# A change to a kernel

A Trainium2 kernel in raw Bass. Each change is traced through the code before it is run; then its result is given, and at the end why.

## The inputs

From the reference program:

~~~python
kernel_name = 'mk_cond_seq_d2_seqx_r4_d025d2'
~~~

The reference program's inputs, by name, type and shape:

~~~text
x: float32 [32, 256, 256]
itok_B_34_63: int32 [32]
fside_Bx16xSxS_0: float32 [32, 16, 256, 256]
condB_safetyscore: float32 [32]
mask_Bx1xSxS_bk0: bool [32, 1, 256, 256]
L0_cond_W_ada: float32 [256, 512]
L0_cond_b_ada: float32 [512]
L0_cond_Wq: float32 [256, 256]
L0_cond_bq: float32 [256]
L0_cond_Wk: float32 [256, 256]
L0_cond_bk: float32 [256]
L0_cond_Wv: float32 [256, 256]
L0_cond_bv: float32 [256]
L0_cond_Wo: float32 [256, 256]
L0_cond_bo: float32 [256]
L0_cond_W1: float32 [256, 1024]
L0_cond_b1: float32 [1024]
L0_cond_W2: float32 [1024, 256]
L0_cond_b2: float32 [256]
L0_cond_g2: float32 [256]
L0_cond_beta2: float32 [256]
L1_cond_U: float32 [256, 32]
L1_cond_V: float32 [256, 32]
L1_cond_safety_bias: float32 [256]
L1_cond_gate_w1: float32 [64, 256]
L1_cond_gate_b1: float32 [64]
L1_cond_gate_w2: float32 [1, 64]
L1_cond_gate_b2: float32 [1]
L1_cond_resp_w: float32 [256, 32]
L1_cond_resp_b: float32 [256]
~~~

## The kernel

This version passes the check below. Parts that the changes do not touch are left out, as marked.

~~~python
from contextlib import ExitStack
import numpy as np
import concourse.bass as bass
from concourse import mybir
F32 = mybir.dt.float32
F32R = mybir.dt.float32r
BF16 = mybir.dt.bfloat16
I32 = mybir.dt.int32
U8 = mybir.dt.uint8
ALU = mybir.AluOpType
ACT = mybir.ActivationFunctionType
P = 128
B, S, D = 32, 256, 256
H, HD = 16, 16
F = 1024
R = 32
GW = 64
QT = S // P
DC = D // P
FC = F // P
HG = 4
NG = H // HG
CH = 8
RING = 4
VW = 32
# ... lines 26 to 40 left out
def f32(a):
    return a.bitcast(F32)
class Batch:
    def __init__(self, off, i=None):
        self.par = off % 2
        self.half = off // 2 if i is None else i + off // 2
        self.n = off if i is None else 2 * i + off
        self.off, self.i = off, i
    def plus(self, k):
        return Batch(self.off + k, self.i)
# ... lines 51 to 54 left out
def run_batches(eng, first, loop_from, loop_to, last, body):
    for b in range(first, loop_from):
        body(Batch(b), b)
    with eng.Fori(0, (loop_to - loop_from) // 2) as i:
        for off in range(2):
            body(Batch(loop_from + off, i), None)
    for b in range(loop_to, last):
        body(Batch(b), b)
def attention_block_kernel(nc, x, itok, fside, score, mask, W_ada, b_ada, Wq, bq, Wk, bk, Wv, bv, Wo, bo,
                           W1, b1, W2, b2, g2, beta2, U, V, safety_bias, gate_w1T, gate_b1, gate_w2T, gate_b2,
                           resp_wT, resp_b, freqs, out):
    with ExitStack() as ctx:
        def sb(name, shape, dt=F32):
            return ctx.enter_context(nc.sbuf_tensor(name, shape, dt))
        def sem(name):
            return ctx.enter_context(nc.semaphore(name))
        x2_d = nc.dram_tensor("x2_d", (B, S, D), F32, kind="Internal").ap()
        wq = sb("wq", [P, DC, D]); wqp = sb("wqp", [P, DC, D]); wkp = sb("wkp", [P, DC, D]); wk = sb("wk", [P, DC, D]); wv = sb("wv", [P, DC, D]); wo = sb("wo", [P, DC, D])
        w1 = sb("w1", [P, DC, F]); w2 = sb("w2", [P, FC, D]); wada = sb("wada", [P, 2, 2 * D])
# ... lines 74 to 76 left out
        ident = sb("ident", [P, P]); later = sb("later", [P, R, R]); expo = sb("expo", [P, 2, 2])
# ... lines 78 to 83 left out
        uv = sb("uv", [P, 2, DC, R]); ucol = sb("ucol", [P, 2, DC]); gsb = sb("gsb", [P, 2, R]); gii = sb("gii", [P, 2])
        nrm = sb("nrm", [P, 2]); nrme = sb("nrme", [P, 2]); rnrm = sb("rnrm", [P, 2]); qcol = sb("qcol", [P, 2, DC]); gprod = sb("gprod", [P, 2, DC, R]); coef = sb("coef", [P, 2, R])
        respT = sb("respT", [R, D]); gram = sb("gram", [R, R]); t1 = sb("t1", [R, D]); t2 = sb("t2", [R, D]); uoT = sb("uoT", [R, D]); resp_m = sb("resp_m", [P, DC, D])
# ... lines 87 to 99 left out
        vt_at = nc.sbuf_base - 4 * 2 * QT * H * VW
        mk = sb("mk", [P, 2, QT, S], U8); maskv = sb("maskv", [P, QT, S])
        nmax = sb("nmax", [P, 2, H, QT])
        pv_sb = sb("pv_sb", [P, 2, NG, S]); rec = sb("rec", [P, QT, H]); ctxn = sb("ctxn", [P, QT, D]); ctxT = sb("ctxT", [P, DC, S]); x2s = sb("x2s", [P, 2, QT, D])
        def lay(name, shape, at):
            return nc.alloc_sbuf_tensor_at(name, shape, F32R, offset=at)[:]
        w1s = [lay("w1_high", [P, DC, F], ring_at), lay("w1_rest", [P, DC, F], ring_at + 4 * DC * F)]
        w2s_at = ring_at + 4 * 2 * DC * F
# ... lines 108 to 114 stand in the diff
        place = [0, 0]
        def carve(*shape):
            n = int(np.prod(shape))
            i = 0 if place[0] + n <= regions[0].shape[1] else 1
            a = regions[i][:, place[i]:place[i] + n]
            place[i] += n
# ... lines 121 to 134 stand in the diff
        pooled = sb("pooled", [P, DC]); h1 = sb("h1", [P, GW]); h1w = sb("h1w", [P, GW]); zsum = sb("zsum", [P, 1]); gth = sb("gth", [P, 1]); strg = sb("strg", [P, 2])
        st6b = sb("st6b", [P, QT, 6]); mvb = sb("mvb", [P, 2, QT, 2]); vpeb = sb("vpeb", [P, QT]); rstdb = sb("rstdb", [P, QT]); mnegb = sb("mnegb", [P, QT]); nmrb = sb("nmrb", [P, QT])
        bank = [ctx.enter_context(nc.psum_tensor(f"bank{i}", [P, 512], F32)) for i in range(8)]
        def tiles2(i):
            return bank[i][:].rearrange("p (a s) -> p a s", a=2)
        score_ps = [tiles2(r) for r in range(HG)]
# ... lines 141 to 144 left out
        s_load = sem("s_load"); s_load_ada = sem("s_load_ada"); s_load_att = sem("s_load_att"); s_load_t = sem("s_load_t"); s_load_q = sem("s_load_q"); s_load_k = sem("s_load_k"); s_load_qkb = sem("s_load_qkb"); s_perm = sem("s_perm"); s_bqk = sem("s_bqk"); s_const = sem("s_const"); s_dve0 = sem("s_dve0"); s_red = sem("s_red"); s_sin = sem("s_sin"); s_emb = sem("s_emb")
        s_act0 = sem("s_act0"); s_adaps = sem("s_adaps");
        s_gcol = sem("s_gcol"); s_gram = sem("s_gram"); s_gii = sem("s_gii"); s_gnrm = sem("s_gnrm"); s_gp = sem("s_gp"); s_grec = sem("s_grec"); s_gcoef = sem("s_gcoef"); s_gprod = sem("s_gprod"); s_gupd = sem("s_gupd"); s_gself = sem("s_gself")
        s_rm = sem("s_rm"); s_rmc = sem("s_rmc")
        s_x = [sem("s_x0"), sem("s_x1")]; s_mk = [sem("s_mk0"), sem("s_mk1")]; s_bias = [sem(f"s_bias{i}") for i in range(RING)]
        s_x2st = [sem("s_x2st0"), sem("s_x2st1")]
        s_maskv = sem("s_maskv"); s_masked = sem("s_masked"); s_pool = sem("s_pool"); s_rstd = sem("s_rstd")
        s_stats6 = sem("s_stats6"); s_stats = sem("s_stats"); s_reduced = sem("s_reduced"); s_ptd = sem("s_ptd"); s_xT = sem("s_xT")
        s_qev = sem("s_qev"); s_kev = sem("s_kev"); s_v = sem("s_v"); s_xres = sem("s_xres"); s_rec = sem("s_rec"); s_ctxn = sem("s_ctxn"); s_x2 = sem("s_x2")
        s_xn = sem("s_xn"); s_exp = sem("s_exp"); s_pta = sem("s_pta"); s_pvc = sem("s_pvc"); s_ctxT = sem("s_ctxT")
        s_qk = sem("s_qk"); s_tp = sem("s_tp"); s_pv = sem("s_pv"); s_xtp = sem("s_xtp"); s_qp = sem("s_qp"); s_kp = sem("s_kp"); s_vp = sem("s_vp"); s_xb = sem("s_xb")
# ... lines 156 to 162 stand in the diff
            return w.rearrange("(c p) n -> p c n", p=P)
        def load_x01(sp, i):
            sp.dma_start(xt[:, i], x[i].rearrange("(t p) d -> p t d", p=P)).then_inc(s_x[i], 16)
# ... lines 166 to 169 left out
        loads_rest = [(dst, src, s_load) for dst, src in [
# ... lines 171 to 187 left out
        def _(sp):
# ... lines 189 to 199 left out
            def load_bias(b, c):
                slot = 2 * b.par + c
                for qt in range(QT):
                    sp.dma_start(ring[:, slot, qt], bias_chunk(b, c, qt)).then_inc(s_bias[slot], 16)
            def load_x(b):
                sp.wait_ge(s_xn, b.n - 1)
                sp.dma_start(xt[:, b.par], x_view(b)).then_inc(s_x[b.par], 16)
            load_mask(Batch(0))
            load_bias(Batch(0), 0)
            load_x01(sp, 1)
            load_mask(Batch(1))
            load_bias(Batch(0), 1)
            load_x(Batch(2))
            load_bias(Batch(1), 0)
            load_bias(Batch(1), 1)
# ... lines 215 to 226 stand in the diff
                if n is None or n >= 2:
                    store_x2(b.plus(-2))
                if n is None or n + 2 < B:
                    sp.wait_ge(s_maskv, b.n + 1)
                    sp.nop(nofuse=True)
                    load_mask(b.plus(2))
                if n is None or n + 2 < B:
# ... lines 234 to 248 stand in the diff
            def body2(b, n):
                if n is None or n + 2 < B:
                    sp.wait_ge(s2_yn, b.n + 1)
                    sp.wait_ge(s2_yb, b.n + 1)
                    load_y(b.plus(2))
# ... lines 254 to 256 left out
            for par in range(2):
                sp.wait_ge(s_out[par], 16 * B // 2)
        @block.gpsimd
        def _(pool):
# ... lines 261 to 270 left out
            def gs_norm(i):
                pool.wait_ge(s_gii, i + 1)
                pool.nop(nofuse=True)
                nc.gpsimd.tensor_tensor(nrm[:], gii[:], expo[:, 1], ALU.pow).then_inc(s_gp, 1)
                pool.wait_ge(s_gp, i + 2)
                pool.nop(nofuse=True)
                nc.gpsimd.tensor_scalar(nrme[:], nrm[:], GS_EPS, 1.0, ALU.add, ALU.mult).then_inc(s_gnrm, 1)
            def gs_update(i):
# ... lines 279 to 286 left out
            def inv_std(b):
# ... lines 288 to 297 left out
            def normalise_x(b):
                pool.wait_ge(s_rstd, b.n + 1)
                if b.i is not None or b.off >= 1:
                    pool.wait_ge(s_xtp, b.n)
                pool.nop(nofuse=True)
                for t in range(QT):
                    ins = nc.gpsimd.tensor_scalar(xn[:, t], xt[:, b.par, t], rstd[:, t:t + 1], nmr[:, t:t + 1], ALU.mult, ALU.add)
                ins.then_inc(s_xn, 1)
            def mask_values(b):
                pool.wait_ge(s_mk[b.par], 16 * b.half + 16)
                if b.i is not None or b.off >= 1:
                    pool.wait_ge(s_masked, 2 * NG * b.n)
                pool.nop(nofuse=True)
                nc.gpsimd.tensor_scalar(maskv[:], mk[:, b.par], MASKED, 1.0, ALU.mult, ALU.mult).then_inc(s_maskv, 1)
                pool.wait_ge(s_maskv, b.n + 1)
            def add_mask(b, g):
                slot, h0 = 2 * b.par + g // 2, (g % 2) * HG
                if g % 2 == 0:
                    pool.wait_ge(s_bias[slot], 32 * b.half + 32)
                for qt in range(QT):
# ... lines 318 to 344 stand in the diff
                    pool.wait_ge(s2_rstd, b.n)
                pool.nop(nofuse=True)
# ... lines 347 to 354 left out
            def add_b2(b):
                pool.wait_ge(s_y[b.par], 16 * b.half + 16)
# ... lines 357 to 368 stand in the diff
            def link(ins):
                chain[0] += 1
# ... lines 371 to 373 left out
            def stats(b):
                dve.wait_ge(s_x[b.par], 16 * b.half + 16)
# ... lines 376 to 437 left out
            def gs_products(b):
# ... lines 439 to 442 left out
                nc.vector.tensor_copy(gii[:], gs_ps[:, :, bass.ds(i, 1)].rearrange("p a r -> p (a r)"))
                ahead = later[:, bass.ds(i, 1)].to_broadcast([P, 2, R])
                nc.vector.scalar_tensor_tensor(gsb[:], gs_ps, -1.0, ahead, ALU.mult, ALU.mult).then_inc(s_gii, 1)
            def gs_reciprocal(i):
                dve.wait_ge(s_gnrm, i + 1)
                nc.vector.reciprocal(rnrm[:], nrme[:]).then_inc(s_grec, 1)
# ... lines 449 to 461 stand in the diff
                    dve.wait_ge(s_qk, NG * b.n + h // HG + 1)
                for qt in range(QT):
                    v = ring[:, slot, qt, h % CH]
                    if h % HG == 0:
                        dve.wait_ge(s_masked, 2 * NG * b.n + 2 * (h // HG) + qt + 1)
                    dve.nop(nofuse=True)
                    nc.vector.tensor_tensor_reduce(out=v, in0=score_ps[h % HG][:, qt], in1=v, scale=-1.0, scalar=ROW_MAX_NEG,
                                                   op0=ALU.add, op1=ALU.min, accum_out=nmax[:, b.par, h, qt:qt + 1]).then_inc(s_reduced, 1)
            def copy_pT(b, h):
                dve.wait_ge(s_tp, H * b.n + h + 1)
                free_pT(dve, b, h)
                nc.vector.tensor_copy(pT[:, h % (2 * HG)], tp_ps[h % 2]).then_inc(s_ptd, 1)
# ... lines 474 to 499 left out
            def normalise_ctx(b, qt):
                dve.wait_ge(s_cn, 2 * b.n + qt + 1)
                heads = nat_ps[:].rearrange("p (h w) -> p h w", w=VW)
                nc.vector.reciprocal(rec[:, qt].unsqueeze(2), heads[:, :, HD:HD + 1]).then_inc(s_rec, 1)
                dve.wait_ge(s_rec, 2 * b.n + qt + 1)
                nc.vector.tensor_tensor(ctxn[:, qt].rearrange("p (h d) -> p h d", d=HD), heads[:, :, 0:HD],
                                        rec[:, qt].unsqueeze(2).to_broadcast([P, H, HD]), ALU.mult).then_inc(s_ctxn, 1)
            def x2_out(b):
                dve.wait_ge(s_o, b.n + 1)
                if b.i is not None or b.off >= 2:
                    dve.wait_ge(s_x2st[b.par], 16 * b.half)
                dve.wait_ge(s_xres, b.n + 1)
                nc.vector.tensor_tensor(x2s[:, b.par], tail_ps, xres[:, b.par], ALU.add).then_inc(s_x2, 1)
# ... lines 513 to 528 left out
            def stats2(b):
                dve.wait_ge(s_y[b.par], 16 * b.half + 16)
# ... lines 531 to 539 left out
                dve.nop(nofuse=True)
# ... lines 541 to 550 stand in the diff
            def body(b, n):
                main = n is None or n < B
                prep = n is None or n + 1 < B
                tail = n is None or n >= 1
                if n is None or n >= 2:
                    x2_out(b.plus(-2))
# ... lines 557 to 565 left out
                if tail:
                    gs_reciprocal(b.plus(-1).n)
                if main:
                    reduces(b, (5, 6, 7))
                    copy_pT(b, 3)
# ... lines 571 to 578 stand in the diff
                if tail:
                    normalise_ctx(b.plus(-1), 0)
                if main:
                    reduce_head(b, 8)
                if tail:
                    normalise_ctx(b.plus(-1), 1)
# ... lines 585 to 592 left out
                if prep:
# ... lines 594 to 596 left out
                if main:
                    reduces(b, (12, 13, 14, 15))
# ... lines 599 to 618 stand in the diff
                    dve.wait_ge(s2_up, 4 * (b.n - 1))
                nc.vector.tensor_tensor(hTs[1][:, b.par], hT, f32(hTs[0][:, b.par]), ALU.subtract).then_inc(s2_hl, 1)
            def gate_pair(b, j):
                dve.wait_ge(s2_th, 4 * b.n + j + 1)
                if j in U_ACT:
                    dve.wait_ge(s2_ua, u_done(True, b, j))
                else:
                    if b.i is not None or b.off >= 1:
                        dve.wait_ge(s2_g, 4 * (b.n - 1) + j + 1)
                    for f in range(2):
                        ins = nc.vector.tensor_scalar(up[:, j, f], tiles2(j)[:, f], b1c[:, 2 * j + f:2 * j + f + 1], None, ALU.add)
                    ins.then_inc(s2_u, 1)
                    dve.wait_ge(s2_u, u_done(False, b, j))
                if b.i is not None or b.off >= 1:
                    dve.wait_ge(s2_gl, 4 * (b.n - 1) + j + 1)
                nc.vector.scalar_tensor_tensor(gT[:, 2 * j:2 * j + 2], th[:, j], 1.0, up[:, j], ALU.add, ALU.mult).then_inc(s2_g, 1)
            def gT_rest(b, j):
                dve.wait_ge(s2_gh, 4 * b.n + j + 1)
                if b.i is not None or b.off >= 2:
                    dve.wait_ge(s2_dn, b.n - 1)
                pair = slice(2 * j, 2 * j + 2)
                nc.vector.tensor_tensor(gTs[1][:, b.par, pair], gT[:, pair], f32(gTs[0][:, b.par, pair]), ALU.subtract).then_inc(s2_gl, 1)
# ... lines 641 to 655 left out
            def strength(b):
# ... lines 657 to 659 left out
                nc.vector.tensor_scalar(strg[:, b.par:b.par + 1], gth[:], 1.0, modh[:, bass.ds(b.n, 1)], ALU.add, ALU.mult).then_inc(s2_str, 1)
            def hidT_rest(b):
# ... lines 662 to 664 left out
                nc.vector.tensor_tensor(hidTs[1], hidT, f32(hidTs[0]), ALU.subtract).then_inc(s2_hidl, 1)
            def rsp_out(b):
# ... lines 667 to 669 left out
                nc.vector.tensor_tensor(rsp[:], tiles2(5), cb[:].unsqueeze(1).to_broadcast([P, QT, D]), ALU.add).then_inc(s2_rs, 1)
            def fin_out(b):
                dve.wait_ge(s2_hid, b.n + 1)
                dve.wait_ge(s2_rs, b.n + 1)
                dve.wait_ge(s2_str, b.n + 1)
# ... lines 675 to 684 stand in the diff
                tail2 = n is None or n >= 2
                if main:
                    gate_pair(b, 0)
                if tail:
# ... lines 689 to 694 stand in the diff
                    gate_pair(b, 1)
                    gT_rest(b, 0)
                    if n is None or n + 1 < B:
                        hT_rest(b.plus(1))
# ... lines 699 to 702 left out
                if main:
                    gate_pair(b, 2)
                    gT_rest(b, 1)
                if tail:
# ... lines 707 to 709 left out
                    fin_out(b.plus(-2))
# ... lines 711 to 717 stand in the diff
                act.dma_start(dst, src).then_inc(s_load_att, 16)
# ... lines 719 to 724 left out
            def exp_head(b, h):
                slot = 2 * b.par + h // CH
                for qt in range(QT):
                    v = ring[:, slot, qt, h % CH]
                    act.wait_ge(s_reduced, 2 * H * b.n + 2 * h + qt + 1)
                    nc.scalar.activation(v, v, ACT.Exp, bias=nmax[:, b.par, h, qt:qt + 1], scale=-1.0).then_inc(s_exp, 1)
            def copy_pT(b, h):
                act.wait_ge(s_tp, H * b.n + h + 1)
                free_pT(act, b, h)
                nc.scalar.activation(pT[:, h % (2 * HG)], tp_ps[h % 2], ACT.Copy).then_inc(s_pta, 1)
            def pv_out(b, g):
                act.wait_ge(s_pv, NG * b.n + g + 1)
                if g == 0 and (b.i is not None or b.off >= 2):
                    act.wait_ge(s_cn, 2 * (b.n - 1))
                nc.scalar.activation(pv_sb[:, b.par, g], pv_ps, ACT.Copy).then_inc(s_pvc, 1)
            def ctxT_out(b):
                act.wait_ge(s_cT, b.n + 1)
                nc.scalar.activation(ctxT[:], tail_ps, ACT.Copy).then_inc(s_ctxT, 1)
            def column(i):
                return uv[:, :, :, bass.ds(i, 1)].rearrange("p a c r -> p a (c r)")
            def gs_column(i):
                nc.scalar.activation(ucol[:], column(i), ACT.Copy).then_inc(s_gcol, 1)
            def gs_coefficients(i):
                act.wait_ge(s_grec, i + 1)
                for a in range(2):
                    nc.scalar.activation(qcol[:, a], ucol[:, a], ACT.Copy, scale=rnrm[:, a:a + 1])
                    ins = nc.scalar.activation(coef[:, a], gsb[:, a], ACT.Copy, scale=rnrm[:, a:a + 1])
                ins.then_inc(s_gcoef, 1)
            def gs_write(i):
                act.wait_ge(s_gupd, i + 1)
                act.nop(nofuse=True)
                nc.scalar.activation(column(i), qcol[:], ACT.Copy).then_inc(s_gself, 1)
            act.wait_ge(s_load_att, 16 * len(loads_att))
            def yn_out(b):
                act.wait_ge(s2_rstd, b.n + 1)
                act.wait_ge(s_y[b.par], 16 * b.half + 16)
                if b.i is not None or b.off >= 1:
                    act.wait_ge(s2_yt, b.n)
# ... lines 763 to 833 stand in the diff
                    act.wait_ge(s2_hl, b.n)
                for c in range(DC):
                    ins = nc.scalar.activation(hT[:, c], tiles2(7)[:, c], ACT.Identity, bias=be2c[:, c:c + 1], scale=g2c[:, c:c + 1])
                ins.then_inc(s2_hf, 1)
                act.wait_ge(s2_hf, b.n + 1)
                if b.i is not None or b.off >= 2:
                    act.wait_ge(s2_up, 4 * (b.n - 1))
                nc.scalar.activation(hTs[0][:, b.par], hT, ACT.Copy).then_inc(s2_hT, 1)
            def tanh_pair(b, j):
                act.wait_ge(s2_up, 4 * b.n + j + 1)
                if b.i is not None or b.off >= 1:
                    act.wait_ge(s2_g, 4 * (b.n - 1) + j + 1)
                for f in range(2):
                    ins = nc.scalar.activation(th[:, j, f], tiles2(j)[:, f], ACT.Tanh, bias=b1t[:, 2 * j + f:2 * j + f + 1], scale=0.5 * GELU_A)
                ins.then_inc(s2_th, 1)
# ... lines 849 to 852 left out
            def gT_high(b, j):
                act.wait_ge(s2_g, 4 * b.n + j + 1)
                if b.i is not None or b.off >= 2:
                    act.wait_ge(s2_dn, b.n - 1)
                pair = slice(2 * j, 2 * j + 2)
                nc.scalar.activation(gTs[0][:, b.par, pair], gT[:, pair], ACT.Copy).then_inc(s2_gh, 1)
            def hidT_out(b):
                act.wait_ge(s2_hidp, b.n + 1)
                if b.i is not None or b.off >= 1:
                    act.wait_ge(s2_r, b.n)
                    act.wait_ge(s2_h1p, b.n)
                    act.wait_ge(s2_hidl, b.n)
                for c in range(DC):
                    ins = nc.scalar.activation(hidT[:, c], tiles2(6)[:, c], ACT.Copy, accum_out=pooled[:, c:c + 1])
                ins.then_inc(s2_hidf, 1)
                act.wait_ge(s2_hidf, b.n + 1)
                nc.scalar.activation(hidTs[0], hidT, ACT.Copy).then_inc(s2_hidT, 1)
            def gate2(b):
                act.wait_ge(s2_zs, b.n + 1)
# ... lines 872 to 883 stand in the diff
                tail2 = n is None or n >= 2
                if main:
# ... lines 886 to 891 stand in the diff
                if main:
                    if n is None or n + 1 < B:
                        hT_out(b.plus(1))
                    tanh_pair(b, 2)
                    gT_high(b, 1)
                    if n is None or n + 2 < B:
                        yn_out(b.plus(2))
                if tail2:
                    gate2(b.plus(-2))
                if main:
                    tanh_pair(b, 3)
# ... lines 903 to 909 stand in the diff
            def ada():
                pe.wait_ge(s_emb, 1)
                pe.wait_ge(s_load_ada, 16 * len(loads_ada))
                for n in range(2 * DC):
                    for c in range(2):
                        ins = mm(bank[5][:, n * B:(n + 1) * B], wada[:, c, n * P:(n + 1) * P], emb[:, c], start=(c == 0), stop=(c == 1))
                ins.then_inc(s_adaps, 1)
            def bias_rows():
                pe.wait_ge(s_perm, 1)
                pe.wait_ge(s_load_qkb, 32)
                mm(bank[6][:, 0:2 * DC], perm[:], bqr[:].rearrange("p t c -> p (t c)"), start=True, stop=True).then_inc(s_bqk, 1)
            def gs_gram(b, n):
# ... lines 922 to 926 left out
                for a in range(2):
                    for c in range(DC):
                        ins = mm(gs_ps[:, a], ucol[:, a, c:c + 1].to_broadcast([P, P]), uv[:, a, c], start=(c == 0), stop=(c == DC - 1))
                ins.then_inc(s_gram, 1)
            def response_matrix(step):
                if step == 0:
# ... lines 933 to 949 stand in the diff
                    pe.wait_ge(s_reduced, 2 * HG * (NG * b.n + g))
# ... lines 951 to 957 left out
                ins.then_inc(s_qk, 1)
            def transposes(b, h):
                slot = 2 * b.par + h // CH
                if b.i is not None or H * b.off + h >= 2:
                    last, bb = (h - 2, b) if h >= 2 else (h - 2 + H, b.plus(-1))
                    if last in ACT_HEADS:
                        pe.wait_ge(s_pta, copied(ACT_HEADS, bb, last))
# ... lines 965 to 971 left out
            def pv(b, g):
# ... lines 973 to 1025 left out
            def ctx_natural(b, qt):
                if qt == 0:
                    pe.wait_ge(s_pvc, NG * b.n + NG)
                else:
                    pe.wait_ge(s_ctxn, 2 * b.n + 1)
                for g in range(NG):
                    ins = nc.tensor.transpose(nat_ps[:, g * P:(g + 1) * P], pv_sb[:, b.par, g, qt * P:(qt + 1) * P], ident[:])
                ins.then_inc(s_cn, 1)
            def ctx_transpose(b, main):
                pe.wait_ge(s_ctxn, 2 * b.n + 2)
                if main:
                    pe.wait_ge(s_pvc, NG * b.n + NG + 1)
                for c in range(DC):
                    for t in range(QT):
                        ins = nc.tensor.transpose(tail_ps[:, c, t * P:(t + 1) * P], ctxn[:, t, c * P:(c + 1) * P], ident[:])
                ins.then_inc(s_cT, 1)
            def project_o(b, main):
                pe.wait_ge(s_ctxT, b.n + 1)
                if main:
                    pe.wait_ge(s_pvc, NG * b.n + NG + 2)
                for t in range(QT):
                    for c in range(DC):
                        ins = mm(tail_ps[:, t], ctxT[:, c, t * P:(t + 1) * P], wo[:, c], start=(c == 0), stop=(c == DC - 1))
                ins.then_inc(s_o, 1)
# ... lines 1050 to 1059 left out
            def y_transpose(b):
# ... lines 1061 to 1067 left out
            def body(b, n):
                main = n is None or n < B
                prep = n is None or n + 1 < B
                tail = n is None or n >= 1
# ... lines 1072 to 1107 left out
                if main:
# ... lines 1109 to 1111 left out
                    pv(b, 1)
                if prep:
                    scores(b.plus(1), 0)
# ... lines 1115 to 1140 stand in the diff
                    if b.i is None and b.off == 0:
                        pe.wait_ge(s2_wl, 1)
                if b.i is not None or b.off >= 1:
                    if j in U_ACT:
                        pe.wait_ge(s2_ua, u_done(True, b.plus(-1), j))
                    else:
                        pe.wait_ge(s2_u, u_done(False, b.plus(-1), j))
# ... lines 1148 to 1153 left out
                ins.then_inc(s2_up, 1)
# ... lines 1155 to 1175 left out
            def gate_h1(b):
                pe.wait_ge(s2_hidf, b.n + 1)
# ... lines 1178 to 1180 left out
            def response(b):
                pe.wait_ge(s2_hidl, b.n + 1)
                if b.i is not None or b.off >= 1:
                    pe.wait_ge(s2_rs, b.n)
                else:
                    pe.wait_ge(s2_ml, 1)
                for t in range(QT):
                    for c in range(DC):
                        for k, (kx, kw) in enumerate(HI_LO):
# ... lines 1190 to 1202 stand in the diff
                    gate_h1(b.plus(-2))
                if tail:
# ... lines 1205 to 1207 left out
                if main:
                    up_pair(b, 2)
                if tail:
                    down(b.plus(-1), 1)
                if main:
# ... lines 1213 to 1219 stand in the diff
    from concourse.bass_utils import run_bass_kernel_spmd as _run
    a = {k: np.asarray(v) for k, v in inputs.items()}
# ... lines 1222 to 1246 left out
~~~

## The check

Each version is built for the chip and then run in the instruction-level simulator with its race detector on. The run must end, and the outputs must be finite and agree with the reference within bounds. A version can fail by a data race, a semaphore race, a deadlock, NaN or inf, wrong values, a read of memory that it has not written, or a refusal by the build. The simulator fills memory that was never written with NaN and refuses most reads of bytes that still belong to an earlier tile. The race detector takes semaphore waits and drains, with what follows from them, as order. Queue order serves between TensorE's matmuls and transposes, except in the row-tile case below; on another engine it does not order a compute instruction's write after an earlier compute instruction's read, whatever the distance. It also counts as data races, when nothing orders them, two engines on one PSUM bank and 32-partition quadrant, reads included; two matmuls from different row tiles of one tiling mode into one bank and quadrant; and two Pool instructions in which different Q7 cores both read or both write the same 16 partitions, the cores being counted from each operand's start partition. A wait on an engine's compute instruction covers its earlier compute instructions. Most reads of SBUF or PSUM bytes last written under another tensor's name are refused, padding included.

## Change 1, to the kernel above

~~~diff
--- before.py
+++ after.py
@@ -108,7 +108,8 @@
         w2s = [lay("w2_high", [P, FC, D], w2s_at), lay("w2_rest", [P, FC, D], w2s_at + 4 * FC * D)]
         gTs_at = w2s_at + 4 * 2 * FC * D
         gTs = [lay("gT_high", [P, 2, FC, S], gTs_at), lay("gT_rest", [P, 2, FC, S], gTs_at + 4 * 2 * FC * S)]
-        hTs = [lay("hT_high", [P, 2, DC, S], vt_at), lay("hT_rest", [P, 2, DC, S], vt_at + 4 * 2 * DC * S)]
+        hT_parts = lay("hT_parts", [P, 2, 2, DC, S], vt_at)
+        hTs = [hT_parts[:, :, k] for k in range(2)]
         hidTs = [lay("hidT_high", [P, DC, S], xt_at), lay("hidT_rest", [P, DC, S], xt_at + 4 * DC * S)]
         resp_ms = [lay("resp_m_high", [P, DC, D], xres_at), lay("resp_m_rest", [P, DC, D], xres_at + 4 * DC * D)]
         regions = [work[:], pT[:].rearrange("p h t s -> p (h t s)")]
@@ -121,14 +122,14 @@
             if len(shape) == 2:
                 return a.rearrange("p (a b) -> p a b", a=shape[0])
             return a.rearrange("p (a b c) -> p a b c", a=shape[0], b=shape[1])
+        th = carve(4, 2, S)
+        hid = carve(2, QT, D)
         y2 = carve(2, QT, D)
         yb = carve(2, QT, D)
         yn = carve(QT, D)
         hT = carve(DC, S)
-        th = carve(4, 2, S)
         up = carve(4, 2, S)
         gT = carve(FC, S)
-        hid = carve(2, QT, D)
         hidT = carve(DC, S)
         rsp = carve(QT, D)
         fin = carve(2, QT, D)
@@ -156,7 +157,7 @@
         s_cn = sem("s_cn"); s_cT = sem("s_cT"); s_o = sem("s_o")
         s_y = [sem("s_y0"), sem("s_y1")]; s_out = [sem("s_out0"), sem("s_out1")]
         s2_six = sem("s2_six"); s2_stats = sem("s2_stats"); s2_pool = sem("s2_pool"); s2_rstd = sem("s2_rstd"); s2_yb = sem("s2_yb"); s2_yn = sem("s2_yn")
-        s2_yt = sem("s2_yt"); s2_hT = sem("s2_hT"); s2_up = sem("s2_up"); s2_th = sem("s2_th"); s2_u = sem("s2_u"); s2_ua = sem("s2_ua"); s2_w = sem("s2_w"); s2_wl = sem("s2_wl"); s2_hf = sem("s2_hf"); s2_hl = sem("s2_hl"); s2_gh = sem("s2_gh"); s2_gl = sem("s2_gl"); s2_hidf = sem("s2_hidf"); s2_hidl = sem("s2_hidl"); s2_m = sem("s2_m"); s2_ml = sem("s2_ml"); s2_g = sem("s2_g"); s2_dn = sem("s2_dn")
+        s2_yt = sem("s2_yt"); s2_hT = sem("s2_hT"); s2_up = sem("s2_up"); s2_th = sem("s2_th"); s2_u = sem("s2_u"); s2_ua = sem("s2_ua"); s2_w = sem("s2_w"); s2_wd = sem("s2_wd"); s2_wl = sem("s2_wl"); s2_hf = sem("s2_hf"); s2_hl = sem("s2_hl"); s2_gh = sem("s2_gh"); s2_gl = sem("s2_gl"); s2_hidf = sem("s2_hidf"); s2_hidl = sem("s2_hidl"); s2_m = sem("s2_m"); s2_ml = sem("s2_ml"); s2_g = sem("s2_g"); s2_dn = sem("s2_dn")
         s2_hid = sem("s2_hid"); s2_hidp = sem("s2_hidp"); s2_hidT = sem("s2_hidT"); s2_r = sem("s2_r"); s2_h1p = sem("s2_h1p"); s2_h1 = sem("s2_h1"); s2_zs = sem("s2_zs")
         s2_z = sem("s2_z"); s2_str = sem("s2_str"); s2_rs = sem("s2_rs"); s2_fin = sem("s2_fin")
         def columns(w):
@@ -215,12 +216,17 @@
             def store_x2(b):
                 sp.wait_ge(s_x2, b.n + 1)
                 sp.dma_start(x2_d[bass.ds(b.n, 1)].rearrange("a (t p) d -> p (a t) d", p=P), x2s[:, b.par]).then_inc(s_x2st[b.par], 16)
+            def load_y(b):
+                sp.wait_ge(s_x2st[b.par], 16 * b.half + 16)
+                sp.dma_start(y2[:, b.par], x2_d[bass.ds(b.n, 1)].rearrange("a (t p) d -> p (a t) d", p=P)).then_inc(s_y[b.par], 16)
             def body(b, n):
                 if n is None or n + 3 < B:
                     load_x(b.plus(3))
                 if n == B - 3:
                     for dst, src, loaded in loads_rest:
                         sp.dma_start(dst, src).then_inc(loaded, 16)
+                    load_y(Batch(0))
+                    load_y(Batch(1))
                 if n is None or 1 <= n < B - 1:
                     sp.wait_ge(s_tp, H * b.n)
                     load_bias(b.plus(1), 1)
@@ -234,15 +240,9 @@
                     sp.wait_ge(s_tp, H * b.n + CH)
                     load_bias(b.plus(2), 0)
             run_batches(sp, 0, 3, B - 3, B, body)
-            def load_y(b):
-                sp.wait_ge(s_x2st[b.par], 16 * b.half + 16)
-                sp.dma_start(y2[:, b.par], x2_d[bass.ds(b.n, 1)].rearrange("a (t p) d -> p (a t) d", p=P)).then_inc(s_y[b.par], 16)
             def store_out(b):
                 sp.wait_ge(s2_fin, b.n + 1)
                 sp.dma_start(out[bass.ds(b.n, 1)].rearrange("a (t p) d -> p (a t) d", p=P), fin[:, b.par]).then_inc(s_out[b.par], 16)
-            sp.wait_ge(s_qk, NG * B)
-            load_y(Batch(0))
-            load_y(Batch(1))
             store_x2(Batch(B - 2))
             store_x2(Batch(B - 1))
             sp.wait_ge(s_pv, NG * B)
@@ -318,27 +318,6 @@
                     v = ring[:, slot, qt, h0:h0 + HG]
                     m = maskv[:, qt:qt + 1].to_broadcast([P, HG, S])
                     nc.gpsimd.tensor_tensor(v, v, m, ALU.add).then_inc(s_masked, 1)
-            inv_std(Batch(0))
-            normalise_x(Batch(0))
-            def body(b, n):
-                main = n is None or n < B
-                step = n is None or n >= 1
-                if main:
-                    mask_values(b)
-                    add_mask(b, 0)
-                if n is None or n + 1 < B:
-                    inv_std(b.plus(1))
-                    normalise_x(b.plus(1))
-                if main:
-                    add_mask(b, 1)
-                if step:
-                    gs_norm(b.plus(-1).n)
-                if main:
-                    add_mask(b, 2)
-                    add_mask(b, 3)
-                if step:
-                    gs_update(b.plus(-1).n)
-            run_batches(pool, 0, 3, B - 3, B + 1, body)
             def inv_std2(b):
                 pool.wait_ge(s2_stats, b.n + 1)
                 if b.i is not None or b.off >= 1:
@@ -357,12 +336,39 @@
                 if b.i is not None or b.off >= 2:
                     pool.wait_ge(s2_hid, b.n - 1)
                 nc.gpsimd.tensor_tensor(yb[:, b.par], y2[:, b.par], b2b[:].unsqueeze(1).to_broadcast([P, QT, D]), ALU.add).then_inc(s2_yb, 1)
+            inv_std(Batch(0))
+            normalise_x(Batch(0))
+            def body(b, n):
+                main = n is None or n < B
+                step = n is None or n >= 1
+                if main:
+                    mask_values(b)
+                    add_mask(b, 0)
+                if n is None or n + 1 < B:
+                    inv_std(b.plus(1))
+                    normalise_x(b.plus(1))
+                if main:
+                    add_mask(b, 1)
+                if step:
+                    gs_norm(b.plus(-1).n)
+                if main:
+                    add_mask(b, 2)
+                    add_mask(b, 3)
+                if n == B - 1:
+                    inv_std2(Batch(0))
+                if step:
+                    gs_update(b.plus(-1).n)
+            run_batches(pool, 0, 3, B - 3, B, body)
+            gs_norm(B - 1)
+            inv_std2(Batch(1))
+            gs_update(B - 1)
+            add_b2(Batch(0))
             def body2(b, n):
                 if n is None or n < B:
                     inv_std2(b)
                 if n is None or n >= 1:
                     add_b2(b.plus(-1))
-            run_batches(pool, 0, 4, B, B + 1, body2)
+            run_batches(pool, 2, 4, B, B + 1, body2)
         @block.vector
         def _(dve):
             chain = [0]
@@ -449,13 +455,13 @@
             def response_matrix(step):
                 dve.wait_ge(s_rm, step + 1)
                 if step == 0:
-                    nc.vector.tensor_copy(gram[:], bank[0][0:R, 0:R])
-                    nc.vector.tensor_copy(t1[:], bank[1][0:R, 0:D])
-                    nc.vector.tensor_copy(uoT[:], bank[2][0:R, 0:D]).then_inc(s_rmc, 1)
+                    nc.vector.tensor_copy(gram[:], bank[5][0:R, 0:R])
+                    nc.vector.tensor_copy(t1[:], bank[5][0:R, D:2 * D])
+                    nc.vector.tensor_copy(uoT[:], bank[4][0:R, 0:D]).then_inc(s_rmc, 1)
                 if step == 1:
-                    nc.vector.tensor_copy(t2[:], bank[3][0:R, 0:D]).then_inc(s_rmc, 1)
+                    nc.vector.tensor_copy(t2[:], bank[4][0:R, D:2 * D]).then_inc(s_rmc, 1)
                 if step == 2:
-                    nc.vector.tensor_copy(resp_m[:], tiles2(1)).then_inc(s_rmc, 1)
+                    nc.vector.tensor_copy(resp_m[:], tiles2(5)).then_inc(s_rmc, 1)
             def reduce_head(b, h):
                 slot = 2 * b.par + h // CH
                 if h % HG == 0:
@@ -541,10 +547,14 @@
                 for t in range(QT):
                     ins = nc.vector.bn_aggr(mvb[:, b.par, t], st6b[:, t])
                 ins.then_inc(s2_stats, 1)
-            def split_weights(i):
-                w, (high, rest) = ((w1, w1s), (w2, w2s))[i]
-                dve.wait_ge(s2_w, i + 1)
-                nc.vector.tensor_tensor(rest, w[:], f32(high), ALU.subtract).then_inc(s2_wl, 1)
+            def split_up_weights():
+                dve.wait_ge(s_tp, H * (B - 1))
+                nc.vector.tensor_copy(w1s[0], w1[:]).then_inc(s2_wd, 1)
+                dve.wait_ge(s2_wd, 1)
+                nc.vector.tensor_tensor(w1s[1], w1[:], f32(w1s[0]), ALU.subtract).then_inc(s2_wl, 1)
+            def down_weights_rest():
+                dve.wait_ge(s2_w, 1)
+                nc.vector.tensor_tensor(w2s[1], w2[:], f32(w2s[0]), ALU.subtract).then_inc(s2_wl, 1)
             def reduces(b, heads):
                 for h in heads:
                     reduce_head(b, h)
@@ -571,8 +581,6 @@
                 if n == 0:
                     stats(Batch(2))
                     stats_end(Batch(2))
-                if n == B:
-                    stats2(Batch(1))
                 if prep:
                     q_out(b.plus(1), 0)
                     q_out(b.plus(1), 1)
@@ -599,20 +607,15 @@
                     gs_products(b)
                     if n is None or n + 3 < B:
                         stats(b.plus(3))
+                    if n == B - 1:
+                        stats2(Batch(0))
+                        split_up_weights()
                     copy_pT(b, 11)
                 if prep:
                     reduces(b.plus(1), (0, 1, 2))
-                if n == B:
-                    response_matrix(0)
-                    split_weights(0)
-                    response_matrix(1)
-                    response_matrix(2)
             reduces(first, (0, 1, 2))
             v_out(first)
             run_batches(dve, 0, 3, B - 3, B, body)
-            stats2(Batch(0))
-            body(Batch(B), B)
-            x2_out(Batch(B - 1))
             def hT_rest(b):
                 dve.wait_ge(s2_hT, b.n + 1)
                 if b.i is not None or b.off >= 2:
@@ -675,10 +678,28 @@
                 if b.i is not None or b.off >= 2:
                     dve.wait_ge(s_out[b.par], 16 * b.half)
                 nc.vector.scalar_tensor_tensor(fin[:, b.par], rsp[:], strg[:, b.par:b.par + 1], hid[:, b.par], ALU.mult, ALU.add).then_inc(s2_fin, 1)
-            hT_rest(Batch(0))
-            split_weights(1)
-            dve.wait_ge(s2_m, 1)
-            nc.vector.tensor_tensor(resp_ms[1], resp_m[:], f32(resp_ms[0]), ALU.subtract).then_inc(s2_ml, 1)
+            def response_rest():
+                dve.wait_ge(s2_m, 1)
+                nc.vector.tensor_tensor(resp_ms[1], resp_m[:], f32(resp_ms[0]), ALU.subtract).then_inc(s2_ml, 1)
+            zero, last = Batch(0), Batch(B - 1)
+            hT_rest(zero)
+            x2_out(Batch(B - 2))
+            gs_reciprocal(B - 1)
+            stats2(Batch(1))
+            normalise_ctx(last, 0)
+            gate_pair(zero, 0)
+            normalise_ctx(last, 1)
+            gate_pair(zero, 1)
+            gT_rest(zero, 0)
+            down_weights_rest()
+            gate_pair(zero, 2)
+            gT_rest(zero, 1)
+            hT_rest(Batch(1))
+            gate_pair(zero, 3)
+            x2_out(last)
+            response_matrix(0)
+            gT_rest(zero, 2)
+            stats2(Batch(2))
             def body2(b, n):
                 main = n is None or n < B
                 tail = n is None or 1 <= n <= B
@@ -689,6 +710,10 @@
                     gT_rest(b.plus(-1), 3)
                 if tail2:
                     hidT_rest(b.plus(-2))
+                if n == 1:
+                    response_matrix(1)
+                    response_matrix(2)
+                    response_rest()
                 if n is None or n + 2 < B:
                     stats2(b.plus(2))
                 if main:
@@ -711,7 +736,7 @@
                 if main:
                     gate_pair(b, 3)
                     gT_rest(b, 2)
-            run_batches(dve, 0, 3, B - 3, B + 2, body2)
+            run_batches(dve, 1, 3, B - 3, B + 2, body2)
         @block.scalar
         def _(act):
             for dst, src in loads_att:
@@ -763,71 +788,6 @@
                 for t in range(QT):
                     ins = nc.scalar.activation(yn[:, t], y2[:, b.par, t], ACT.Identity, bias=nmrb[:, t:t + 1], scale=rstdb[:, t:t + 1])
                 ins.then_inc(s2_yn, 1)
-            def split_weights(i):
-                act.wait_ge(s_tp, H * B)
-                act.wait_ge(s_pv, NG * B)
-                w, high = ((w1, w1s[0]), (w2, w2s[0]))[i]
-                nc.scalar.activation(high, w[:], ACT.Copy).then_inc(s2_w, 1)
-            def body(b, n):
-                main = n is None or n < B
-                prep = n is None or n + 1 < B
-                tail = n is None or n >= 1
-                if main:
-                    exp_head(b, 1)
-                    exp_head(b, 2)
-                    copy_pT(b, 0)
-                    exp_head(b, 3)
-                    copy_pT(b, 1)
-                    copy_pT(b, 2)
-                    exp_head(b, 4)
-                if tail:
-                    pv_out(b.plus(-1), 2)
-                if main:
-                    exp_head(b, 5)
-                if tail:
-                    pv_out(b.plus(-1), 3)
-                if main:
-                    exp_head(b, 6)
-                    copy_pT(b, 4)
-                if tail:
-                    gs_coefficients(b.plus(-1).n)
-                if main:
-                    exp_head(b, 7)
-                    exp_head(b, 8)
-                    copy_pT(b, 5)
-                    copy_pT(b, 6)
-                    exp_head(b, 9)
-                    pv_out(b, 0)
-                    exp_head(b, 10)
-                if tail:
-                    gs_write(b.plus(-1).n)
-                if n == B:
-                    yn_out(Batch(0))
-                    split_weights(0)
-                if main:
-                    gs_column(b.n)
-                    copy_pT(b, 8)
-                    exp_head(b, 11)
-                    copy_pT(b, 9)
-                if tail:
-                    ctxT_out(b.plus(-1))
-                if main:
-                    exp_head(b, 12)
-                    copy_pT(b, 10)
-                    exp_head(b, 13)
-                    pv_out(b, 1)
-                    exp_head(b, 14)
-                    exp_head(b, 15)
-                    copy_pT(b, 12)
-                    copy_pT(b, 13)
-                if prep:
-                    exp_head(b.plus(1), 0)
-                if main:
-                    copy_pT(b, 14)
-                    copy_pT(b, 15)
-            exp_head(Batch(0), 0)
-            run_batches(act, 0, 3, B - 3, B + 1, body)
-            last = Batch(B - 1)
             def hT_out(b):
                 act.wait_ge(s2_yt, b.n + 1)
                 if b.i is not None or b.off >= 1:
@@ -872,12 +832,93 @@
                 if b.i is not None or b.off >= 1:
                     act.wait_ge(s2_str, b.n)
                 nc.scalar.activation(gth[:], zsum[:], ACT.Tanh, bias=gb2h[:], scale=0.5).then_inc(s2_z, 1)
-            hT_out(Batch(0))
-            split_weights(1)
-            act.wait_ge(s_rmc, 3)
-            act.wait_ge(s_x2, B)
-            nc.scalar.activation(resp_ms[0], resp_m[:], ACT.Copy).then_inc(s2_m, 1)
+            def down_weights_high():
+                act.wait_ge(s_tp, H * (B - 1))
+                act.wait_ge(s_load, 16 * len(loads_rest))
+                nc.scalar.activation(w2s[0], w2[:], ACT.Copy).then_inc(s2_w, 1)
+            def body(b, n):
+                main = n is None or n < B
+                prep = n is None or n + 1 < B
+                tail = n is None or n >= 1
+                if main:
+                    exp_head(b, 1)
+                    exp_head(b, 2)
+                    copy_pT(b, 0)
+                    exp_head(b, 3)
+                    copy_pT(b, 1)
+                    copy_pT(b, 2)
+                    exp_head(b, 4)
+                if tail:
+                    pv_out(b.plus(-1), 2)
+                if main:
+                    exp_head(b, 5)
+                if tail:
+                    pv_out(b.plus(-1), 3)
+                if main:
+                    exp_head(b, 6)
+                    copy_pT(b, 4)
+                if tail:
+                    gs_coefficients(b.plus(-1).n)
+                if main:
+                    exp_head(b, 7)
+                    exp_head(b, 8)
+                    copy_pT(b, 5)
+                    copy_pT(b, 6)
+                    exp_head(b, 9)
+                    pv_out(b, 0)
+                    exp_head(b, 10)
+                if tail:
+                    gs_write(b.plus(-1).n)
+                if main:
+                    gs_column(b.n)
+                    copy_pT(b, 8)
+                    exp_head(b, 11)
+                    copy_pT(b, 9)
+                if tail:
+                    ctxT_out(b.plus(-1))
+                if main:
+                    exp_head(b, 12)
+                    copy_pT(b, 10)
+                    exp_head(b, 13)
+                    pv_out(b, 1)
+                    exp_head(b, 14)
+                    exp_head(b, 15)
+                    if n == B - 1:
+                        yn_out(Batch(0))
+                    copy_pT(b, 12)
+                    copy_pT(b, 13)
+                if prep:
+                    exp_head(b.plus(1), 0)
+                if main:
+                    copy_pT(b, 14)
+                    if n == B - 1:
+                        hT_out(Batch(0))
+                    copy_pT(b, 15)
+            exp_head(Batch(0), 0)
+            run_batches(act, 0, 3, B - 3, B, body)
+            last = Batch(B - 1)
+            def response_high():
+                act.wait_ge(s_rmc, 3)
+                act.wait_ge(s_x2, B)
+                nc.scalar.activation(resp_ms[0], resp_m[:], ACT.Copy).then_inc(s2_m, 1)
+            pv_out(last, 2)
+            pv_out(last, 3)
+            gs_coefficients(B - 1)
+            zero = Batch(0)
+            tanh_pair(zero, 0)
+            gs_write(B - 1)
             yn_out(Batch(1))
+            tanh_pair(zero, 1)
+            act.wait_ge(s_tp, H * B)
+            gT_high(zero, 0)
+            ctxT_out(last)
+            down_weights_high()
+            tanh_pair(zero, 2)
+            gT_high(zero, 1)
+            hT_out(Batch(1))
+            tanh_pair(zero, 3)
+            gT_high(zero, 2)
+            yn_out(Batch(2))
             def body2(b, n):
                 main = n is None or n < B
                 tail = n is None or 1 <= n <= B
@@ -886,6 +927,8 @@
                     tanh_pair(b, 0)
                 if tail:
                     gT_high(b.plus(-1), 3)
+                if n == 1:
+                    response_high()
                 if main:
                     tanh_pair(b, 1)
                     gT_high(b, 0)
@@ -903,7 +946,7 @@
                     gT_high(b, 2)
                 if tail:
                     hidT_out(b.plus(-1))
-            run_batches(act, 0, 3, B - 3, B + 2, body2)
+            run_batches(act, 1, 3, B - 3, B + 2, body2)
         @block.tensor
         def _(pe):
             mm = nc.tensor.matmul
@@ -933,17 +976,17 @@
                     pe.wait_ge(s_gself, R)
                     pe.wait_ge(s_reduced, 2 * H * B)
                     for c in range(DC):
-                        mm(bank[0][0:R, 0:R], uv[:, 1, c], uv[:, 1, c], start=(c == 0), stop=(c == DC - 1))
-                    mm(bank[1][0:R, 0:D], uv[0:R, 0, 0], respT[:], start=True, stop=True)
+                        mm(bank[5][0:R, 0:R], uv[:, 1, c], uv[:, 1, c], start=(c == 0), stop=(c == DC - 1))
+                    mm(bank[5][0:R, D:2 * D], uv[0:R, 0, 0], respT[:], start=True, stop=True)
                     for c in range(DC):
-                        ins = nc.tensor.transpose(bank[2][0:R, c * P:(c + 1) * P], uv[:, 0, c], ident[:])
+                        ins = nc.tensor.transpose(bank[4][0:R, c * P:(c + 1) * P], uv[:, 0, c], ident[:])
                 if step == 1:
                     pe.wait_ge(s_rmc, 1)
-                    ins = mm(bank[3][0:R, 0:D], gram[:], t1[:], start=True, stop=True)
+                    ins = mm(bank[4][0:R, D:2 * D], gram[:], t1[:], start=True, stop=True)
                 if step == 2:
                     pe.wait_ge(s_rmc, 2)
                     for c in range(DC):
-                        ins = mm(bank[1][:, c * D:(c + 1) * D], uoT[:, c * P:(c + 1) * P], t2[:], start=True, stop=True)
+                        ins = mm(bank[5][:, c * D:(c + 1) * D], uoT[:, c * P:(c + 1) * P], t2[:], start=True, stop=True)
                 ins.then_inc(s_rm, 1)
             def scores(b, g):
                 if b.i is not None or NG * b.off + g >= 1:
@@ -1115,26 +1158,20 @@
                 if main:
                     transposes(b, 12)
                     transposes(b, 13)
-                if n == B:
-                    response_matrix(0)
                 if tail:
                     project_o(b.plus(-1), main)
-                if n == B:
-                    y_transpose(Batch(0))
-                    response_matrix(1)
                 if main:
                     transposes(b, 14)
                 if prep:
                     x_back(b.plus(1), True)
+                if n == B - 1:
+                    pe.wait_ge(s_gii, B)
+                    y_transpose(Batch(0))
                 if main:
                     transposes(b, 15)
                     pv(b, 2)
-                if n == B:
-                    response_matrix(2)
-            run_batches(pe, 0, 3, B - 3, B + 1, body)
+            run_batches(pe, 0, 3, B - 3, B, body)
             last = Batch(B - 1)
-            pe.wait_ge(s_x2, B)
-            pe.wait_ge(s_rmc, 3)
             def up_pair(b, j):
                 if j == 0:
                     pe.wait_ge(s2_hl, b.n + 1)
@@ -1190,13 +1227,30 @@
                             ins = mm(tiles2(5)[:, t], hidTs[kx][:, c, t * P:(t + 1) * P], resp_ms[kw][:, c],
                                      start=(c == 0 and k == 0), stop=(c == DC - 1 and k == len(HI_LO) - 1))
                 ins.then_inc(s2_r, 1)
+            zero = Batch(0)
+            pv(last, 3)
+            pe.wait_ge(s_reduced, 2 * H * B)
+            up_pair(zero, 0)
+            ctx_natural(last, 0)
+            up_pair(zero, 1)
+            ctx_natural(last, 1)
+            up_pair(zero, 2)
+            ctx_transpose(last, False)
+            y_transpose(Batch(1))
+            up_pair(zero, 3)
+            project_o(last, False)
+            response_matrix(0)
             def body2(b, n):
                 main = n is None or n < B
                 tail = n is None or 1 <= n <= B
                 tail2 = n is None or n >= 2
                 if main:
                     up_pair(b, 0)
+                    if n == 1:
+                        response_matrix(1)
                     up_pair(b, 1)
+                    if n == 1:
+                        response_matrix(2)
                     if n is None or n + 1 < B:
                         y_transpose(b.plus(1))
                 if tail2:
@@ -1213,7 +1267,7 @@
                     up_pair(b, 3)
                 if tail:
                     hid_transpose(b.plus(-1))
-            run_batches(pe, 0, 3, B - 3, B + 2, body2)
+            run_batches(pe, 1, 3, B - 3, B + 2, body2)
 _NAMES = ['W_ada', 'b_ada', 'Wq', 'bq', 'Wk', 'bk', 'Wv', 'bv', 'Wo', 'bo', 'W1', 'b1', 'W2', 'b2', 'g2', 'beta2']
 def kernel(**inputs):
     import concourse.bacc as _bacc
~~~

### Trace

1. Hunks in order.
 - hTs become slices of one tensor hT_parts [P,2,2,DC,S] at vt_at.
 - carve order: th and hid now come first, then y2, yb, yn, hT, up, gT and the rest.
 - Semaphore s2_wd is new.
 - SP: load_y moves up; load_y(0) and load_y(1) are issued at n == B-3 = 29, and `sp.wait_ge(s_qk, NG * B)` is gone.
 - Pool: body runs 0..B-1; inv_std2(0) enters at n == 31 before gs_update; gs_norm(31), inv_std2(1), gs_update(31) and add_b2(0) follow; body2 starts at 2.
 - DVE: response_matrix moves from banks 0-3 to 4 and 5; split_up_weights and down_weights_rest are new; stats2(0) and the split enter at n == 31; the tail is written out by hand; body2 starts at 1.
 - ACT: the split of w1 is gone, down_weights_high is new; yn_out(0) and hT_out(0) enter at n == 31; the tail is by hand.
 - PE: response_matrix uses banks 4 and 5; y_transpose(0) enters at n == 31 behind s_gii; the tail is by hand; body2 starts at 1.

2. hT_parts size: 2·2·2·256·4 = 8192 bytes. The vt area is 4·2·2·16·32 = 8192 bytes. The same bytes are covered; parity 0 now takes the first 4096. Does hT_out(0) hit V values still needed by batch 31? Batch 31 has parity 1, and 8192/2 = 4096 per parity, assuming parity is vt's outer axis (its declaration is left out). The regrouping fits that.

3. carve: th 2048, hid 1024, y2 1024, yb 1024, yn 512, hT 512, up 2048 come to 8192 elements; gT 2048, hidT 512, rsp 512, fin 1024 come to 4096. pT holds 8·2·256 = 4096. If work has 8192, both orders fit exactly; its declaration, and what else lives there when y2 is loaded at n = 29, are left out.

4. Ring: a slot is 2·8·256 = 4096 elements, 16 KiB. w1s fills slot 0, w2s slot 1, gTs slots 2 and 3. Slots 0 and 1 belong to parity 0, last used by batch 30. `dve.wait_ge(s_tp, H * (B - 1))` gives 496, all transposes through batch 30, so slot 0 is free at the split. gTs (parity 1 slots) are first written by gT_high(0,0), behind `act.wait_ge(s_tp, H * B)`. DVE's gT_rest(0,0) waits on s2_gh, which follows that. Ordered.

5. Does split_up_weights read w1 before its load lands? It prints no s_load wait, while down_weights_high has one. The removed ACT split had none either, so an order came from somewhere not printed, perhaps in stats2 or the DVE body. This stays open on left-out lines.

6. response_matrix in banks 4 and 5: step 1 writes bank 4 columns D:2D after `pe.wait_ge(s_rmc, 1)`; step 2 rewrites bank 5 after s_rmc 2. `pe.wait_ge(s2_ml, 1)` holds response(0). In step 0 the gram group is complete before the t1 matmul's start clears bits in bank 5, and the Trainium skill's PSUM page says that clears bits, not data. No accumulation is lost.

7. Waiting order at n = 31 is next, since new waits were put into every engine's in-order stream. Pool, body(31), reads:
 gs_norm(30); add_mask 2 and 3; `if n == B - 1: inv_std2(Batch(0))`; then gs_update(30).
 inv_std2(0) begins with `pool.wait_ge(s2_stats, b.n + 1)`, so s2_stats must reach 1. run_batches(pool, 0, 3, B - 3, B, body) does reach n = 31.

8. Who raises s2_stats to 1? Only stats2(0), `ins.then_inc(s2_stats, 1)`. The old call before body(Batch(B)) is removed; the only one for batch 0 now stands in DVE body(31), after `gs_products(b)` with b.n = 31. DVE must finish the waits of gs_products(31) first.

9. What does gs_products(31) wait for? Its wait lines are left out, but it copies gs_ps and raises s_gii. gs_ps for step 31 is made by gs_gram, which multiplies `ucol[:, a, c:c + 1]` with uv and ends `ins.then_inc(s_gram, 1)`. ucol for step 31 is written by `gs_column(b.n)` on ACT in body(31). Could gs_products run one step behind? gs_norm(n-1) in Pool body n waits s_gii at n, and each DVE body raises s_gii once, so body n makes step n; the pairing is 31 with 31.

10. What precedes gs_column(31) on ACT? In body(31): gs_coefficients(30), exp and copy work, then `gs_write(b.plus(-1).n)`, which opens with `act.wait_ge(s_gupd, i + 1)`, i = 30, needing s_gupd = 31. ACT issues in order, so gs_column(31) stays behind it.

11. Who raises s_gupd to 31? The eight lines of gs_update on Pool are left out, but no printed instruction on any engine increments s_gupd, and gs_update is the stage between s_gcoef and gs_write. In Pool body(31), gs_update(30) stands after inv_std2(0). The chain is therefore:
 Pool inv_std2(0) waits for DVE stats2(0);
 stats2(0) stands behind gs_products(31), which needs s_gram 32;
 gs_gram(31) needs gs_column(31);
 gs_column(31) stands behind gs_write(30), which needs s_gupd 31;
 s_gupd 31 comes from gs_update(30), behind inv_std2(0) on Pool.
 The chain closes on itself.

12. Might something break it? Could s2_stats have reached 1 earlier? stats2(1) comes in the DVE tail, later still. Does a middle trip show the cycle? At n = 15 Pool goes from add_mask 3 straight to gs_update(14), no s2_stats wait, so gs_write(14), gs_column(15) and gs_products(15) proceed. Only n = 31 inserts the wait. The old code ran inv_std2(0) in body2 after the whole Pool body, so gs_update never stood behind it.

13. Remaining places. Pool's tail puts inv_std2(1) before gs_update(31); stats2(1) on DVE follows gs_reciprocal(31), which needs only gs_norm(31), issued earlier, so that place alone closes no cycle. y_transpose(0) on PE waits s_gii = 32, also from gs_products(31), and is caught in the same stop. ACT's yn_out(0) waits s2_rstd, after gs_write(30) in order, and is never reached.

14. Ranking: the cycle of step 11 holds on every schedule, since each edge is program order or a semaphore wait; the w1 load order of step 5 is only possible. Pool, DVE, ACT and PE are expected to stop in batch 31, with s2_stats at 0 and s_gupd at 30. The forecast is a deadlock.

Verdict before the run: it deadlocks (chance of passing: 6 in 100).

### Result

The version deadlocked.

~~~text
DeadlockException: Deadlock detected!
simulate(): machine quiescent with 5 timeline(s) still parked — deadlock:
  Core 0: DVE waits for PE, PE waits for ACT, ACT waits for PL, PL waits for DVE.
  The program has branches, so an instruction said to be still to come may never run.
  Core 0: DVE is stuck at I-2094 (EventSemaphore, just before kernel.py:449): s_gram (Sem117) is 31 and must be >= 32. PE I-6700 (Matmult, kernel.py:972) would add 1, but comes 4 instructions after I-6696, where PE is stuck.
  Core 0: PE is stuck at I-6696 (EventSemaphore, just before kernel.py:972): s_gcol (Sem116) is 31 and must be >= 32. ACT I-3939 (Activation, kernel.py:771) would add 1, but comes 2 instructions after I-3937, where ACT is stuck.
  Core 0: ACT is stuck at I-3937 (EventSemaphore, just before kernel.py:781): s_gupd (Sem124) is 30 and must be >= 31. PL I-757 (TensorTensor, kernel.py:286) would add 1, but comes 10 instructions after I-743, where PL is stuck; 1 more instruction would add to it.
  Core 0: PL is stuck at I-743 (EventSemaphore, just before kernel.py:326): s2_stats (Sem175) is 0 and must be >= 1. DVE I-2104 (BNStatsAggregate, kernel.py:548) would add 1, but comes 7 instructions after I-2094, where DVE is stuck; 7 more instructions would add to it.
  Core 0: SP is stuck at I-263 (DMACopy, kernel.py:218): s_x2 (Sem153) is 30 and must be >= 31. DVE I-2117 (TensorTensor, kernel.py:518) would add 1, but comes 14 instructions after I-2094, where DVE is stuck; 1 more instruction would add to it.
~~~

## Trying a fix

Step 11 found this fault. The message closes the same ring: s_gram 31 of 32, s_gcol 31 of 32, s_gupd 30 of 31, s2_stats 0 of 1. A repair can let `gs_update(30)` issue on Pool before `inv_std2(Batch(0))`; swapping them keeps the early statistics in batch 31.

~~~diff
--- before.py
+++ after.py
@@ -355,8 +355,8 @@
                     add_mask(b, 2)
                     add_mask(b, 3)
+                if step:
+                    gs_update(b.plus(-1).n)
                 if n == B - 1:
                     inv_std2(Batch(0))
-                if step:
-                    gs_update(b.plus(-1).n)
             run_batches(pool, 0, 3, B - 3, B, body)
             gs_norm(B - 1)
~~~

With the swap, s_gupd reaches 31 without s2_stats, so gs_write(30), gs_column(31), gs_gram(31) and gs_products(31) proceed, then stats2(0) frees inv_std2(0). The printed waits of the tails show no second ring. What remains is a fault the stop hid: split_up_weights prints no s_load wait, and load_y(0) now writes carved space at n = 29, whose other users are left out. A pass is somewhat more likely than not. Chance of passing: 62 in 100.

The patched version passed the check.

The pass confirms that the stop is gone and that the simulator found no fault behind it; the patched version was not run on a chip. The swap cures the fault and adds no wait. It gives up issuing `inv_std2(Batch(0))` ahead of gs_update(30) on Pool, the order that closed the ring. Moving stats2(0) ahead of `gs_products(b)` on DVE might also open the ring, but no run tried it.

## Why change 1 failed

An instruction behind an unmet wait in one engine's stream is not issued, so a wait must not stand before work that its own producer needs. The rule comes from the code's waits and the message. Before the change inv_std2(0) ran in body2, after Pool's whole body loop. The Trainium skill's page on debugging hangs names an unsatisfiable set of semaphore waits as a cause, so a chip would hang too (not run).

The trace in hindsight. The forecast of a deadlock was right. Step 11 decided it, with steps 7 to 10 supplying the edges. Steps 9 and 11 inferred from left-out lines that gs_products waits for s_gram and that Pool's gs_update raises s_gupd; the message bears out both. Step 14 lists four engines and leaves out SP, the fifth parked. Step 13's claim that inv_std2(1) before gs_update(31) closes no cycle is borne out, since the patched version keeps that order and passed. The w1 load order of step 5 rests on left-out lines. The patched version keeps the split's printed lines, and its pass shows only that the simulator met no fault there.

To carry over. When a wait is moved ahead of other work in an engine's stream, follow the instruction that meets it back through each engine's stream, and check that none of its prerequisites is issued behind the new wait.
